# A change to a kernel

A Trainium2 kernel in Tile. Each change is traced through the code before it is run; then its result is given, and at the end why.

## The inputs

The reference program's inputs, by name, type and shape:

~~~text
x: float32 [2, 512, 64, 64]
L0_conv_W_q: float32 [512, 512]
L0_conv_b_q: float32 [512]
L0_conv_W_kv: float32 [512, 1024]
L0_conv_b_kv: float32 [1024]
L0_conv_temperature: float32 [8, 1, 1]
L0_conv_query_embedding: float32 [8, 1, 64]
L0_conv_learnable_tokens: float32 [8, 64, 9]
L0_conv_learnable_bias: float32 [8, 1, 9]
L0_conv_W_sr: float32 [512, 512]
L0_conv_b_sr: float32 [512]
L0_conv_ln_g: float32 [512]
L0_conv_ln_b: float32 [512]
L0_conv_W_proj: float32 [512, 512]
L0_conv_b_proj: float32 [512]
L1_conv_w_q: float32 [512, 512]
L1_conv_w_off1: float32 [64]
L1_conv_b_off1: float32 [64]
L1_conv_w_off2: float32 [2, 64]
L1_conv_w_kv: float32 [1024, 512]
L1_conv_w_out: float32 [512, 512]
L1_conv_b_out: float32 [512]
L2_conv_w1: float32 [32, 512]
L2_conv_b1: float32 [32]
L2_conv_w2: float32 [512, 32]
L2_conv_b2: float32 [512]
L3_conv_Wq: float32 [512, 512]
L3_conv_Wk: float32 [512, 512]
L3_conv_Wv: float32 [512, 512]
L3_conv_Wo: float32 [512, 512]
L3_conv_proj: float32 [256, 64]
~~~

## The kernel

This version passes the check below. Parts that the changes do not touch are left out, as marked.

~~~python
from contextlib import ExitStack
import concourse.bass as bass
import concourse.tile as tile
from concourse import mybir
from concourse._compat import with_exitstack
F32 = mybir.dt.float32
I32 = mybir.dt.int32
AF = mybir.ActivationFunctionType
ALU = mybir.AluOpType
AX = mybir.AxisListType
PSUM = bass.MemoryType.PSUM
P = 128
C = 512
KC = C // P
W = 64
N = W * W
TB = 512
NB = N // TB
NT = TB // P
NH = 8
HD = 64
NK = 256
C_ID, C_GRP, C_MEAN, C_ONE, C_E2, C_TAP, C_Y, C_X, C_MH = (
    0, 128, 256, 384, 512, 514, 540, 572, 573)
C_N = 589
V_BQ, V_BK, V_BSR, V_LNG, V_LNB, V_QE, V_TEMP = 0, 4, 12, 16, 20, 24, 28
V_WOFF, V_BOFF, V_BOUT, V_B2, V_B1, V_LB, V_WOFF2 = 32, 33, 34, 38, 42, 43, 47
V_N = 49
def bcast(ap, axis, n):
    a = ap.unsqueeze(axis)
    shape = list(a.shape)
    shape[axis] = n
    return a.to_broadcast(shape)
class Net:
    def __init__(self, tc, cst, vec):
        self.tc, self.nc = tc, tc.nc
        self.cst, self.vec = cst, vec
        self.ident = cst[:, C_ID:C_ID + P]
        self.grp = cst[:, C_GRP:C_GRP + P]
        self.mean = cst[:, C_MEAN:C_MEAN + P]
        self.one = cst[:, C_ONE:C_ONE + P]
        self.e2 = cst[:, C_E2:C_E2 + 2]
        self.mhalf = cst[:, C_MH:C_MH + 16]
    def group_stats(self, X, sp, pp):
        nc = self.nc
        mv = sp.tile([P, KC, 2], F32, name="gn_mv")
        for kc in range(KC):
            st = sp.tile([P, NB, 6], F32, name="gn_st", bufs=2)
            for b in range(NB):
                nc.vector.bn_stats(st[:, b, :], X[:, kc, b * TB:(b + 1) * TB])
            nc.vector.bn_aggr(mv[:, kc, :], st.rearrange("p b s -> p (b s)"))
        ps = pp.tile([P, TB], F32, name="mm")
        nc.tensor.matmul(ps[:, :KC], self.grp, mv[:, :, 0], start=True, stop=True)
        nmean = sp.tile([P, KC], F32, name="gn_nmean")
        nc.scalar.mul(nmean, ps[:, :KC], -1.0)
        var = sp.tile([P, KC], F32, name="gn_var")
# ... lines 57 to 59 left out
        ps = pp.tile([P, TB], F32, name="mm")
        nc.tensor.matmul(ps[:, :KC], self.grp, var, start=True, stop=True)
        nc.vector.tensor_scalar(var, ps[:, :KC], 1e-5, None, ALU.add)
        rstd = sp.tile([P, KC], F32, name="gn_rstd")
        nc.gpsimd.tensor_tensor(rstd, var, self.mhalf[:, :KC], ALU.pow)
        return nmean, rstd, mv
    def scale_rows(self, w, rstd):
        for kc in range(KC):
            self.nc.vector.tensor_scalar(w[:, kc], w[:, kc], rstd[:, kc:kc + 1], None, ALU.mult)
    def shift_bias(self, dst, w, nmean, pp, add=None):
        nc = self.nc
        oc_n = dst.shape[1]
        ps = pp.tile([P, TB], F32, name="mm")
        for oc in range(oc_n):
            for kc in range(KC):
                nc.tensor.matmul(ps[:, oc:oc + 1], w[:, kc, oc * P:(oc + 1) * P],
                                 nmean[:, kc:kc + 1], start=(kc == 0), stop=(kc == KC - 1))
        if add is None:
            nc.vector.tensor_copy(dst, ps[:, :oc_n])
        else:
            nc.vector.tensor_tensor(dst, ps[:, :oc_n], add, ALU.add)
    def shift_row(self, dst, w, nmean, pp):
        nc = self.nc
        ps = pp.tile([P, TB], F32, name="mm")
        for kc in range(KC):
            nc.tensor.matmul(ps, nmean[:, kc:kc + 1].to_broadcast([P, P]), w[:, kc, :],
                             start=(kc == 0), stop=(kc == KC - 1))
        nc.vector.tensor_copy(dst, ps)
    def project(self, ps, w, X, blk):
        for kc in range(KC):
            self.nc.tensor.matmul(ps, w[:, kc, :], X[:, kc, blk * TB:(blk + 1) * TB],
                                  start=(kc == 0), stop=(kc == KC - 1))
    def head_norm(self, out, raw, sq, sp, pp):
        nc = self.nc
        n = raw.free_size() // P
        ps = pp.tile([P, TB], F32, name="mm")
        for t in range(n):
            nc.tensor.matmul(ps[:, 2 * t:2 * t + 2], sq[:, t * P:(t + 1) * P], self.e2,
                             start=True, stop=True)
        rn = sp.tile([P, 2 * NT], F32, name="hn_rn", bufs=2)
        nc.vector.tensor_scalar(rn[:, :2 * n], ps[:, :2 * n], 1e-24, None, ALU.max)
        nc.gpsimd.tensor_tensor(rn[:, :2 * n], rn[:, :2 * n], self.mhalf[:, :2 * n], ALU.pow)
        re = sp.tile([P, 2 * NT, HD], F32, name="hn_re", bufs=1)
        nc.vector.tensor_copy(re[:, :2 * n], bcast(rn[:, :2 * n], 2, HD))
        ps = pp.tile([P, TB], F32, name="mm")
        for t in range(n):
            nc.tensor.transpose(ps[:, t * P:(t + 1) * P],
                                re[:, 2 * t:2 * t + 2].rearrange("p h c -> p (h c)"), self.ident)
        src = ps[:, :n * P]
        if len(out.shape) == 3:
            src = src.rearrange("p (y x) -> p y x", x=W)
            raw = raw.rearrange("p (y x) -> p y x", x=W)
        nc.vector.tensor_tensor(out, raw, src, ALU.mult)
    def scores(self, pS, q, keys, h):
        lo = h * HD
        for t in range(NT):
            self.nc.tensor.matmul(pS[:, t, :], q[lo:lo + HD, t * P:(t + 1) * P],
                                  keys[lo:lo + HD, :], start=True, stop=True)
    def weighted(self, psO, prob, vals, h, sp, pp):
        nc = self.nc
        pTs = []
        for k2 in range(2):
            pT = sp.tile([P, TB], F32, name="pT", bufs=3)
            pTs.append(pT)
            ps = pp.tile([P, TB], F32, name="mm")
            for t in range(NT):
                nc.tensor.transpose(ps[:, t * P:(t + 1) * P], prob[:, t, k2 * P:(k2 + 1) * P],
                                    self.ident)
            if k2:
                nc.vector.tensor_copy(pT, ps)
            else:
                nc.scalar.copy(pT, ps)
        for k2 in range(2):
            nc.tensor.matmul(psO[h * HD:(h + 1) * HD, :], vals[:, k2, :], pTs[k2],
                             start=(k2 == 0), stop=(k2 == 1))
    def layer0(self, X, Y, sp_scale, tokT, d):
        tc, nc, vec = self.tc, self.nc, self.vec
        with tc.tile_pool(name="l0", bufs=1) as sp:
            xs = sp.tile([P, KC, NK], F32, name="xs")
            with tc.tile_pool(name="l0a", bufs=1) as wp, \
                    tc.tile_pool(name="l0p", bufs=4, space=PSUM) as pp:
                w = wp.tile([P, KC, C], F32, name="w_sr")
                nc.sync.dma_start(w, d["W_sr"].rearrange("(kc p) o -> p kc o", p=P))
                nmean, rstd, _ = self.group_stats(X, sp, pp)
                self.pooled_tokens(X, xs, w, nmean, rstd, wp, pp)
            with tc.tile_pool(name="l0b", bufs=2) as wp, \
                    tc.tile_pool(name="l0s", bufs=2, space=PSUM) as pps, \
                    tc.tile_pool(name="l0m", bufs=3, space=PSUM) as pp, \
                    tc.tile_pool(name="l0o", bufs=1, space=PSUM) as ppo:
                taps = wp.tile([18, 9, P], F32, name="taps", bufs=1)
                nc.sync.dma_start(taps, d["taps"])
                for cc in range(KC):
                    self.local_chunk(X, Y, cc, xs, nmean, rstd, sp_scale, tokT, taps, d,
                                     wp, pps, pp, ppo)
            with tc.tile_pool(name="l0c", bufs=1) as wp, \
                    tc.tile_pool(name="l0q", bufs=4, space=PSUM) as pp:
                w = wp.tile([P, KC, C], F32, name="w_proj")
                nc.sync.dma_start(w, d["W_proj"].rearrange("(kc p) o -> p kc o", p=P))
                pb = wp.tile([1, C], F32, name="pb")
                nc.sync.dma_start(pb, d["bproj_row"])
                for c4 in range(KC):
                    for r in range(8):
                        ps = pp.tile([P, TB], F32, name="mm")
# ... lines 163 to 169 left out
    def pooled_tokens(self, X, xs, w, nmean, rstd, wp, pp):
        nc, vec = self.nc, self.vec
        self.scale_rows(w, rstd)
        bias = wp.tile([P, KC], F32, name="b_sr")
        self.shift_bias(bias, w, nmean, pp, vec[:, V_BSR:V_BSR + KC])
        for blk in range(NB):
            for oc in range(KC):
                ps = pp.tile([P, TB], F32, name="mm")
                self.project(ps, w[:, :, oc * P:(oc + 1) * P], X, blk)
                g = wp.tile([P, TB], F32, name="sr_g", bufs=3)
                nc.scalar.activation(g, ps, AF.Gelu, bias=bias[:, oc:oc + 1])
                h = wp.tile([P, 8, 16], F32, name="sr_h", bufs=3)
                nc.vector.tensor_reduce(h, g.rearrange("p (y b x) -> p y b x", b=16, x=4),
                                        AX.X, ALU.add)
                dst = xs[:, oc, blk * 32:(blk + 1) * 32]
                nc.vector.tensor_reduce(dst.rearrange("p (a b) -> p a b", b=16),
                                        h.rearrange("p (a y) b -> p a b y", y=4), AX.X, ALU.add)
        nc.vector.tensor_scalar(xs, xs, 1.0 / 16, None, ALU.mult)
        ps = pp.tile([P, TB], F32, name="mm")
        for kc in range(KC):
            nc.tensor.matmul(ps[:, :NK], self.mean, xs[:, kc, :], start=(kc == 0),
                             stop=(kc == KC - 1))
        nc.vector.tensor_tensor(xs, xs, bcast(ps[:, :NK], 1, KC), ALU.subtract)
        sq = wp.tile([P, KC, NK], F32, name="ln_sq")
        nc.scalar.activation(sq, xs, AF.Square)
        ps = pp.tile([P, TB], F32, name="mm")
        for t in range(2):
            for kc in range(KC):
                nc.tensor.matmul(ps[:, t:t + 1], sq[:, kc, t * P:(t + 1) * P], self.mean[:, 0:1],
                                 start=(kc == 0), stop=(kc == KC - 1))
        rs = wp.tile([P, 2], F32, name="ln_rs")
        nc.vector.tensor_scalar(rs, ps[:, :2], 1e-5, None, ALU.add)
        nc.gpsimd.tensor_tensor(rs, rs, self.mhalf[:, :2], ALU.pow)
        ps = pp.tile([P, TB], F32, name="mm")
        for t in range(2):
            nc.tensor.matmul(ps[:, t * P:(t + 1) * P], rs[:, t:t + 1].to_broadcast([P, P]),
                             self.ident, start=True, stop=True)
        nc.vector.tensor_tensor(xs, xs, bcast(ps[:, :NK], 1, KC), ALU.mult)
        for kc in range(KC):
            nc.vector.tensor_scalar(xs[:, kc], xs[:, kc], vec[:, V_LNG + kc:V_LNG + kc + 1],
                                    vec[:, V_LNB + kc:V_LNB + kc + 1], ALU.mult, ALU.add)
    def local_chunk(self, X, Y, cc, xs, nmean, rstd, sp_scale, tokT, taps, d, wp, pps, pp, ppo):
        nc, vec = self.nc, self.vec
        c0 = cc * P
        w3 = wp.tile([P, 3, KC, P], F32, name="w3")
        for i, src in enumerate((d["W_q"][:, c0:c0 + P], d["W_kv"][:, c0:c0 + P],
                                 d["W_kv"][:, C + c0:C + c0 + P])):
            nc.sync.dma_start(w3[:, i], src.rearrange("(kc p) o -> p kc o", p=P))
        wq, wk, wv = w3[:, 0], w3[:, 1], w3[:, 2]
        bk = vec[:, V_BK + cc:V_BK + cc + 1]
        ps = pp.tile([P, TB], F32, name="mm")
        for kc in range(KC):
            nc.tensor.matmul(ps[:, :NK], wk[:, kc, :], xs[:, kc, :], start=(kc == 0),
                             stop=(kc == KC - 1))
        kraw = wp.tile([P, TB], F32, name="raw")
        nc.scalar.activation(kraw[:, :NK], ps[:, :NK], AF.Identity, bias=bk)
        ksq = wp.tile([P, TB], F32, name="sq", bufs=1)
        nc.scalar.activation(ksq[:, :NK], ps[:, :NK], AF.Square, bias=bk)
        kp = wp.tile([P, NK], F32, name="kp")
        self.head_norm(kp, kraw[:, :NK], ksq[:, :NK], wp, pp)
        ps = pp.tile([P, TB], F32, name="mm")
        for kc in range(KC):
            nc.tensor.matmul(ps[:, :NK], wv[:, kc, :], xs[:, kc, :], start=(kc == 0),
                             stop=(kc == KC - 1))
        vraw = wp.tile([P, TB], F32, name="raw")
        nc.scalar.activation(vraw[:, :NK], ps[:, :NK], AF.Identity,
                             bias=vec[:, V_BK + KC + cc:V_BK + KC + cc + 1])
        vp = wp.tile([P, 2, P], F32, name="vp")
        ps = pp.tile([P, TB], F32, name="mm")
        for t in range(2):
            nc.tensor.transpose(ps[:, t * P:(t + 1) * P], vraw[:, t * P:(t + 1) * P], self.ident)
        nc.vector.tensor_copy(vp, ps[:, :NK].rearrange("p (t c) -> p t c", t=2))
        for kc in range(KC):
            nc.vector.tensor_scalar(w3[:, :, kc, :], w3[:, :, kc, :], rstd[:, kc:kc + 1], None,
                                    ALU.mult)
        b3 = wp.tile([P, 3], F32, name="b3")
        ps = pp.tile([P, TB], F32, name="mm")
        for i in range(3):
            for kc in range(KC):
                nc.tensor.matmul(ps[:, i:i + 1], w3[:, i, kc, :], nmean[:, kc:kc + 1],
                                 start=(kc == 0), stop=(kc == KC - 1))
        nc.vector.tensor_tensor(b3, ps[:, :3], vec[:, V_BQ:V_BQ + 12].rearrange(
            "p (i c) -> p c i", c=KC)[:, cc, :], ALU.add)
        halo = {}
        def keys(blk):
            kx = wp.tile([P, 10, W + 2], F32, name="kx", bufs=3)
            vx = wp.tile([P, 10, W + 2], F32, name="vx", bufs=3)
            halo[blk] = kx, vx
            ps = pp.tile([P, TB], F32, name="mm")
            self.project(ps, wk, X, blk)
            raw = wp.tile([P, TB], F32, name="raw")
            nc.scalar.activation(raw, ps, AF.Identity, bias=b3[:, 1:2])
            sq = wp.tile([P, TB], F32, name="sq", bufs=1)
            nc.scalar.activation(sq, ps, AF.Square, bias=b3[:, 1:2])
            self.head_norm(kx[:, 1:9, 1:W + 1], raw, sq, wp, pp)
            ps = pp.tile([P, TB], F32, name="mm")
            self.project(ps, wv, X, blk)
            nc.scalar.activation(vx[:, 1:9, 1:W + 1], ps.rearrange("p (y x) -> p y x", x=W),
                                 AF.Identity, bias=b3[:, 2:3])
            for i, t in enumerate((kx, vx)):
                nc.gpsimd.memset(t[:, :, 0:W + 2:W + 1], 0.0)
                if blk == 0:
                    nc.gpsimd.memset(t[:, 0, 1:W + 1], 0.0)
                else:
                    prev = halo[blk - 1][i]
                    nc.gpsimd.tensor_copy(t[:, 0, 1:W + 1], prev[:, 8, 1:W + 1])
                    nc.gpsimd.tensor_copy(prev[:, 9, 1:W + 1], t[:, 1, 1:W + 1])
                if blk == NB - 1:
                    nc.gpsimd.memset(t[:, 9, 1:W + 1], 0.0)
        def attend(blk):
            kx, vx = halo[blk]
            ps = pp.tile([P, TB], F32, name="mm")
            self.project(ps, wq, X, blk)
            raw = wp.tile([P, TB], F32, name="raw")
            nc.scalar.activation(raw, ps, AF.Identity, bias=b3[:, 0:1])
            sq = wp.tile([P, TB], F32, name="sq", bufs=1)
            nc.scalar.activation(sq, ps, AF.Square, bias=b3[:, 0:1])
            qn = wp.tile([P, TB], F32, name="qn", bufs=1)
            self.head_norm(qn, raw, sq, wp, pp)
            qs = wp.tile([P, TB], F32, name="qs")
            nc.vector.tensor_scalar(qs, qn, vec[:, V_QE + cc:V_QE + cc + 1],
                                    sp_scale[:, cc:cc + 1], ALU.add, ALU.mult)
            ps = pp.tile([P, TB], F32, name="mm")
            nc.tensor.matmul(ps[:18, :], tokT[:, cc, :], qn, start=True, stop=True)
            lt = wp.tile([18, TB], F32, name="lt", bufs=1)
            nc.scalar.activation(lt, ps[:18, :], AF.Identity,
                                 bias=vec[:18, V_LB + cc:V_LB + cc + 1])
            ps = pp.tile([P, TB], F32, name="mm")
            for k in range(9):
                dy, dx = divmod(k, 3)
                pr = wp.tile([P, TB], F32, name="prod", bufs=2)
                nc.vector.tensor_tensor(
                    pr.rearrange("p (y x) -> p y x", x=W),
                    qs.rearrange("p (y x) -> p y x", x=W),
                    kx[:, dy:dy + 8, dx:dx + W], ALU.mult)
                nc.tensor.matmul(ps[:18, :], self.cst[:, C_TAP + 8 - k:C_TAP + 26 - k], pr,
                                 start=(k == 0), stop=(k == 8))
            loc = wp.tile([18, TB], F32, name="loc", bufs=1)
            nc.scalar.copy(loc, ps[:18, :])
            ps = pp.tile([P, TB], F32, name="mm")
            for t in range(NT):
                nc.tensor.transpose(ps[:, t * 18:(t + 1) * 18], loc[:, t * P:(t + 1) * P],
                                    self.ident[:18, :18])
            locT = wp.tile([P, NT, 18], F32, name="locT")
            nc.scalar.copy(locT, ps[:, :NT * 18].rearrange("p (t k) -> p t k", k=18))
            psO = ppo.tile([P, TB], F32, name="psO")
            for h in range(2):
                pS = pps.tile([P, NT, NK], F32, name="pS")
                self.scores(pS, qs, kp, h)
                lh = locT[:, :, 9 * h:9 * h + 9]
                nm = wp.tile([P, NT], F32, name="nm")
                nc.vector.tensor_reduce(nm, pS, AX.X, ALU.max, negate=True)
                nl = wp.tile([P, NT], F32, name="nl")
                nc.vector.tensor_reduce(nl, lh, AX.X, ALU.max, negate=True)
                nc.vector.tensor_tensor(nm, nm, nl, ALU.min)
                prob = wp.tile([P, NT, NK], F32, name="prob", bufs=1)
                sm = wp.tile([P, NT], F32, name="sm")
                for t in range(NT):
                    nc.scalar.activation(prob[:, t, :], pS[:, t, :], AF.Exp, bias=nm[:, t:t + 1],
                                         accum_out=sm[:, t:t + 1])
                nc.vector.tensor_tensor(lh, lh, bcast(nm, 2, 9), ALU.add)
# ... lines 331 to 334 left out
                nc.vector.tensor_tensor(lh, lh, bcast(sm, 2, 9), ALU.mult)
                nc.vector.tensor_tensor(prob, prob, bcast(sm, 2, NK), ALU.mult)
                self.weighted(psO, prob, vp[:, :, h * HD:(h + 1) * HD], h, wp, pp)
            ps = pp.tile([P, TB], F32, name="mm")
            for t in range(NT):
                nc.tensor.transpose(ps[:18, t * P:(t + 1) * P], locT[:, t, :], self.ident)
            nc.vector.tensor_tensor(lt, lt, ps[:18, :], ALU.add)
            acc = wp.tile([P, TB], F32, name="acc", bufs=1)
            for k in range(9):
                dy, dx = divmod(k, 3)
                ps = pp.tile([P, TB], F32, name="mm")
                nc.tensor.matmul(ps, taps[:, k, :], lt, start=True, stop=True)
                pr = acc if k == 0 else wp.tile([P, TB], F32, name="prod", bufs=2)
                nc.vector.tensor_tensor(
                    pr.rearrange("p (y x) -> p y x", x=W),
                    vx[:, dy:dy + 8, dx:dx + W],
                    ps.rearrange("p (y x) -> p y x", x=W), ALU.mult)
                if k:
                    nc.gpsimd.tensor_tensor(acc, acc, pr, ALU.add)
            nc.vector.tensor_tensor(Y[:, cc, blk * TB:(blk + 1) * TB], acc, psO, ALU.add)
        keys(0)
        for blk in range(NB):
            if blk + 1 < NB:
                keys(blk + 1)
            attend(blk)
    def layer1(self, X, Y, d):
        tc, nc, vec = self.tc, self.nc, self.vec
        wkv = Y[:, 0, :].rearrange("p (kc o) -> p kc o", kc=KC)
        wo = Y[:, 1, :KC * C].rearrange("p (kc o) -> p kc o", kc=KC)
        nc.sync.dma_start(wkv, d["w_kv1"].rearrange("(kc p) o -> p kc o", p=P))
        nc.sync.dma_start(wo, d["w_out1"].rearrange("(kc p) o -> p kc o", p=P))
        with tc.tile_pool(name="l1", bufs=1) as sp:
            wq = sp.tile([P, KC, C], F32, name="wq1")
            nc.sync.dma_start(wq, d["w_q1"].rearrange("(kc p) o -> p kc o", p=P))
            keys = sp.tile([P, KC, NK], F32, name="keys")
            vals = sp.tile([P, 2, C], F32, name="vals")
            bq = sp.tile([P, KC], F32, name="bq1")
            with tc.tile_pool(name="l1f", bufs=1) as fp:
                feats = fp.tile([P, KC, NK], F32, name="feats")
                with tc.tile_pool(name="l1a", bufs=1) as wp, \
                        tc.tile_pool(name="l1p", bufs=3, space=PSUM) as pp, \
                        tc.tile_pool(name="l1k", bufs=1, space=PSUM) as ppk:
                    grid = wp.tile([P, 2, NK], F32, name="grid")
                    nc.sync.dma_start(grid, d["grid"])
                    nmean, rstd, _ = self.group_stats(X, sp, pp)
                    self.scale_rows(wq, rstd)
                    self.shift_bias(bq, wq, nmean, pp)
                    ycoord, hatx = self.sample_grid(X, wq, bq, grid, wp, pp)
                    self.sample(X, wq, nmean, ycoord, hatx, feats, wp, pp, ppk)
                with tc.tile_pool(name="l1q", bufs=4, space=PSUM) as pp:
                    for oc in range(KC):
                        ps = pp.tile([P, TB], F32, name="mm")
                        for kc in range(KC):
                            nc.tensor.matmul(ps[:, :NK], wkv[:, kc, oc * P:(oc + 1) * P],
                                             feats[:, kc, :], start=(kc == 0),
                                             stop=(kc == KC - 1))
                        nc.vector.tensor_copy(keys[:, oc, :], ps[:, :NK])
                    for t in range(2):
                        ps = pp.tile([P, TB], F32, name="mm")
# ... lines 394 to 398 left out
            with tc.tile_pool(name="l1b", bufs=2) as wp, \
                    tc.tile_pool(name="l1s", bufs=2, space=PSUM) as pps, \
                    tc.tile_pool(name="l1m", bufs=3, space=PSUM) as pp, \
                    tc.tile_pool(name="l1o", bufs=1, space=PSUM) as ppo:
                for blk in range(NB):
                    att = wp.tile([P, KC, TB], F32, name="att")
                    for cc in range(KC):
                        ps = pp.tile([P, TB], F32, name="mm")
                        self.project(ps, wq[:, :, cc * P:(cc + 1) * P], X, blk)
                        q = wp.tile([P, TB], F32, name="q")
                        nc.scalar.activation(q, ps, AF.Identity, bias=bq[:, cc:cc + 1],
                                             scale=HD ** -0.5)
                        psO = ppo.tile([P, TB], F32, name="psO")
                        for h in range(2):
                            pS = pps.tile([P, NT, NK], F32, name="pS")
                            self.scores(pS, q, keys[:, cc, :], h)
                            nm = wp.tile([P, NT], F32, name="nm")
                            nc.vector.tensor_reduce(nm, pS, AX.X, ALU.max, negate=True)
                            prob = wp.tile([P, NT, NK], F32, name="prob")
                            sm = wp.tile([P, NT], F32, name="sm")
                            for t in range(NT):
                                nc.scalar.activation(prob[:, t, :], pS[:, t, :], AF.Exp,
                                                     bias=nm[:, t:t + 1],
                                                     accum_out=sm[:, t:t + 1])
# ... lines 423 to 428 left out
    def add_projected(self, X, w, att, blk, pp, bias=None):
        nc = self.nc
        for oc in range(KC):
            ps = pp.tile([P, TB], F32, name="mm")
            for kc in range(KC):
                nc.tensor.matmul(ps, w[:, kc, oc * P:(oc + 1) * P], att[:, kc, :],
                                 start=(kc == 0), stop=(kc == KC - 1))
            xx = X[:, oc, blk * TB:(blk + 1) * TB]
            if bias is None:
                nc.vector.tensor_tensor(xx, xx, ps, ALU.add)
            else:
                nc.vector.scalar_tensor_tensor(xx, ps, bias[:, oc:oc + 1], xx, ALU.add, ALU.add)
    def sample_grid(self, X, wq, bq, grid, wp, pp):
        nc, vec = self.nc, self.vec
        ycoord = wp.tile([P, NH, NK], F32, name="ycoord")
        hatx = wp.tile([P, NH, NK], F32, name="hatx")
        woff = vec[:, V_WOFF:V_WOFF + 1]
        gb = wp.tile([P, KC], F32, name="gb")
        nc.vector.tensor_scalar(gb, bq, woff, vec[:, V_BOFF:V_BOFF + 1], ALU.mult, ALU.add)
        xneg = wp.tile([P, 1], F32, name="xneg")
        nc.vector.tensor_scalar(xneg, self.cst[:, C_X:C_X + 1], -1.0, None, ALU.mult)
        for cc in range(KC):
            ps = pp.tile([P, TB], F32, name="mm")
# ... lines 452 to 455 left out
            t = wp.tile([P, NK], F32, name="off_t", bufs=2)
            nc.scalar.activation(t, ps[:, :NK], AF.Gelu, bias=gb[:, cc:cc + 1], scale=woff)
            for h in range(2):
                g, lo = 2 * cc + h, h * HD
                ps = pp.tile([P, TB], F32, name="mm")
# ... lines 461 to 465 left out
                xy = wp.tile([P, 2, NK], F32, name="off_xy", bufs=2)
# ... lines 467 to 472 left out
        nc.scalar.activation(hatx, hatx, AF.Abs, bias=xneg)
        nc.scalar.activation(hatx, hatx, AF.Relu, scale=-1.0, bias=1.0)
        return ycoord, hatx
    def sample(self, X, wq, nmean, ycoord, hatx, feats, wp, pp, ppk):
        nc = self.nc
        row = wp.tile([P, C], F32, name="q_row")
        self.shift_row(row, wq, nmean, pp)
        acc = ppk.tile([P, KC, TB], F32, name="acc")
        n_t = N // P
        for t in range(n_t):
            ps = pp.tile([P, TB], F32, name="mm")
# ... lines 484 to 486 left out
            q = wp.tile([P, C], F32, name="q_tok", bufs=2)
            nc.vector.tensor_tensor(q, ps, row, ALU.add)
            wt = wp.tile([P, NH, NK], F32, name="wt", bufs=2)
# ... lines 490 to 499 left out
    def layer2(self, X, Y, d):
        tc, nc, vec = self.tc, self.nc, self.vec
        with tc.tile_pool(name="l2", bufs=1) as sp:
            w1 = sp.tile([P, KC, 32], F32, name="w1")
            nc.sync.dma_start(w1, d["w1"].rearrange("(kc p) e -> p kc e", p=P))
            w2 = sp.tile([32, C], F32, name="w2")
            nc.sync.dma_start(w2, d["w2"])
            with tc.tile_pool(name="l2p", bufs=2, space=PSUM) as pp:
                c0, d0, wts = self.pool_weights(X, w1, w2, sp, pp)
            with tc.tile_pool(name="l2a", bufs=8, space=PSUM) as ppa:
                for cc in range(KC):
                    self.pool_chunk(X, Y, cc, c0, d0, wts, sp, ppa)
    def pool_weights(self, X, w1, w2, sp, pp):
        nc, vec = self.nc, self.vec
        nmean, rstd, mv = self.group_stats(X, sp, pp)
        gap = sp.tile([P, KC], F32, name="gap")
        nc.vector.tensor_tensor(gap, mv[:, :, 0], nmean, ALU.add)
        nc.vector.tensor_tensor(gap, gap, rstd, ALU.mult)
        ps = pp.tile([P, TB], F32, name="mm")
        for kc in range(KC):
            nc.tensor.matmul(ps[:32, :1], w1[:, kc, :], gap[:, kc:kc + 1], start=(kc == 0),
                             stop=(kc == KC - 1))
        mid = sp.tile([32, 1], F32, name="mid")
        nc.scalar.activation(mid, ps[:32, :1], AF.Relu, bias=vec[:32, V_B1:V_B1 + 1])
        ps = pp.tile([P, TB], F32, name="mm")
# ... lines 525 to 527 left out
        s, q, t, fb, fs = (sp.tile([P, KC], F32, name=f"pw_{n}") for n in ("s", "q", "t", "fb", "fs"))
# ... lines 529 to 531 left out
        qi = sp.tile([P, KC], I32, name="pw_qi")
# ... lines 533 to 539 left out
        wts = sp.tile([P, 7, KC], F32, name="pw_w")
# ... lines 541 to 544 left out
        c0 = sp.tile([P, KC], F32, name="pw_c0")
        d0 = sp.tile([P, KC], F32, name="pw_d0")
# ... lines 547 to 553 left out
    def spread_max(self, out, in_, axis):
        nc = self.nc
        if axis == 1:
            a, b, o = in_[:, :W - 2], in_[:, 2:], out[:, 1:W - 1]
            e_in, e_out = in_[:, 1:W - 1:W - 3], out[:, 0:W:W - 1]
        else:
            a, b, o = in_[:, :, :W - 2], in_[:, :, 2:], out[:, :, 1:W - 1]
            e_in, e_out = in_[:, :, 1:W - 1:W - 3], out[:, :, 0:W:W - 1]
        nc.vector.tensor_tensor(o, a, b, ALU.max)
        nc.scalar.copy(e_out, e_in)
    def pool_chunk(self, X, Y, cc, c0, d0, wts, sp, ppa):
# ... lines 565 to 569 left out
        for j in range(1, 7):
# ... lines 571 to 583 left out
            dg = sp.tile([P, P], F32, name="dg", bufs=3)
            nc.vector.tensor_scalar(dg, self.ident, wts[:, j, cc:cc + 1], None, ALU.mult)
            p2 = Y[:, 2 + j % 2, :]
            for b in range(NB):
                if j == 1:
                    acc = ppa.tile([P, TB], F32, name="acc")
# ... lines 590 to 595 left out
    def layer3(self, X, Y, d, dst, after_keys):
        tc, nc, vec = self.tc, self.nc, self.vec
        load = lambda w, name: nc.sync.dma_start(w, d[name].rearrange("(kc p) o -> p kc o", p=P))
        with tc.tile_pool(name="l3", bufs=1) as sp:
            proj = sp.tile([P, NK], F32, name="proj")
            nc.sync.dma_start(proj, d["proj"])
            nc.vector.tensor_scalar(proj, proj, HD ** -0.25, None, ALU.mult)
            e2h = sp.tile([P, 2], F32, name="e2h")
            nc.vector.tensor_scalar(e2h, self.e2, 0.5 * HD ** -0.5, None, ALU.mult)
            ctxm = sp.tile([P, 2, NH, HD], F32, name="ctxm")
            ksum = sp.tile([P, NH, NK], F32, name="ksum")
            with tc.tile_pool(name="l3w", bufs=2) as ww:
                wk = ww.tile([P, KC, C], F32, name="w3")
                load(wk, "Wk3")
                wv = ww.tile([P, KC, C], F32, name="w3")
                load(wv, "Wv3")
                with tc.tile_pool(name="l3a", bufs=1) as wp:
                    diag = wp.tile([P, N // P, NH], F32, name="diag")
                    with tc.tile_pool(name="l3p", bufs=2, space=PSUM) as pps, \
                            tc.tile_pool(name="l3q", bufs=4, space=PSUM) as pp:
                        nmean, rstd, _ = self.group_stats(X, sp, pp)
                        self.feature_keys(X, Y, wk, nmean, rstd, proj, e2h, diag, wp, pps, pp)
                        wq = ww.tile([P, KC, C], F32, name="w3")
                        load(wq, "Wq3")
                        self.context(X, Y, wv, nmean, rstd, proj, diag, ctxm, ksum, wp, pps, pp)
                        wo = ww.tile([P, KC, C], F32, name="w3")
# ... lines 622 to 624 left out
                with tc.tile_pool(name="l3b", bufs=2) as wp, \
                        tc.tile_pool(name="l3s", bufs=2, space=PSUM) as pps, \
                        tc.tile_pool(name="l3m", bufs=3, space=PSUM) as pp, \
                        tc.tile_pool(name="l3o", bufs=1, space=PSUM) as ppo:
                    self.feature_queries(X, wq, wo, nmean, rstd, proj, e2h, ctxm, ksum, dst, wp,
                                         pps, pp, ppo)
    def feature_keys(self, X, Y, wk, nmean, rstd, proj, e2h, diag, wp, pps, pp):
        nc = self.nc
        self.scale_rows(wk, rstd)
        bk = wp.tile([P, KC], F32, name="bk3")
        self.shift_bias(bk, wk, nmean, pp)
        top = wp.tile([P, NH, NB], F32, name="top")
        for blk in range(NB):
            for cc in range(KC):
                ps = pp.tile([P, TB], F32, name="mm")
# ... lines 640 to 644 left out
                for h in range(2):
                    pS = pps.tile([P, NT, NK], F32, name="pS")
                    self.scores(pS, k, proj, h)
                    nc.vector.tensor_reduce(top[:, 2 * cc + h, blk:blk + 1], pS, AX.XY, ALU.max)
        t8 = wp.tile([P, NH], F32, name="top8")
        nc.vector.tensor_reduce(t8, top, AX.X, ALU.max)
        ps = pp.tile([P, TB], F32, name="mm")
        nc.tensor.transpose(ps[:NH, :P], t8, self.ident)
        m8 = wp.tile([NH, 1], F32, name="m8")
        nc.vector.tensor_reduce(m8, ps[:NH, :P], AX.X, ALU.max)
        ps = pp.tile([P, TB], F32, name="mm")
# ... lines 656 to 659 left out
    def half_norms(self, dst, k, e2h, wp, pp):
        nc = self.nc
        sq = wp.tile([P, TB], F32, name="sq", bufs=2)
        nc.gpsimd.tensor_tensor(sq, k, k, ALU.mult)
        ps = pp.tile([P, TB], F32, name="mm")
        for t in range(NT):
            nc.tensor.matmul(ps[:, 2 * t:2 * t + 2], sq[:, t * P:(t + 1) * P], e2h, start=True,
                             stop=True)
        nc.vector.tensor_copy(dst, ps[:, :2 * NT].rearrange("p (t h) -> p t h", h=2))
    def context(self, X, Y, wv, nmean, rstd, proj, diag, ctxm, ksum, wp, pps, pp):
        nc = self.nc
        self.scale_rows(wv, rstd)
        row = wp.tile([P, C], F32, name="v_row")
        self.shift_row(row, wv, nmean, pp)
        acc = wp.tile([HD + 1, NH, NK], F32, name="ctx")
        for blk in range(NB):
            va = wp.tile([P, NT, NH, HD + 1], F32, name="va", bufs=2)
            nc.gpsimd.memset(va[:, :, :, HD:], 1.0)
            for t in range(NT):
                lo = blk * TB + t * P
                ps = pp.tile([P, TB], F32, name="mm")
# ... lines 681 to 685 left out
            for g in range(NH):
                pS = pps.tile([P, NT, NK], F32, name="pS")
                self.scores(pS, Y[:, g // 2, blk * TB:(blk + 1) * TB], proj, g % 2)
                kf = wp.tile([P, NT, NK], F32, name="kf", bufs=2)
# ... lines 690 to 693 left out
                ps = pp.tile([P, TB], F32, name="mm")
# ... lines 695 to 701 left out
        for g in range(NH):
            ps = pp.tile([P, TB], F32, name="mm")
# ... lines 704 to 707 left out
        for i in range(0, NH, 2):
            ps = pp.tile([P, TB], F32, name="mm")
# ... lines 710 to 713 left out
    def feature_queries(self, X, wq, wo, nmean, rstd, proj, e2h, ctxm, ksum, dst, wp, pps, pp, ppo):
        nc = self.nc
        self.scale_rows(wq, rstd)
        bq = wp.tile([P, KC], F32, name="bq3", bufs=1)
        self.shift_bias(bq, wq, nmean, pp)
        for blk in range(NB):
            att = wp.tile([P, KC, TB], F32, name="att", bufs=1)
            for cc in range(KC):
                ps = pp.tile([P, TB], F32, name="mm")
                self.project(ps, wq[:, :, cc * P:(cc + 1) * P], X, blk)
                q = wp.tile([P, TB], F32, name="q")
                nc.scalar.activation(q, ps, AF.Identity, bias=bq[:, cc:cc + 1])
                dq = wp.tile([P, NT, 2], F32, name="dq")
                self.half_norms(dq, q, e2h, wp, pp)
                psO = ppo.tile([P, TB], F32, name="psO")
                for h in range(2):
                    g = 2 * cc + h
                    pS = pps.tile([P, NT, NK], F32, name="pS")
                    self.scores(pS, q, proj, h)
                    nm = wp.tile([P, NT], F32, name="nm")
                    nc.vector.tensor_reduce(nm, pS, AX.X, ALU.max, negate=True)
                    nc.vector.tensor_tensor(nm, nm, dq[:, :, h], ALU.subtract)
                    qf = wp.tile([P, NT, NK], F32, name="qf")
                    sm = wp.tile([P, NT], F32, name="sm")
                    for t in range(NT):
                        nc.scalar.activation(qf[:, t, :], pS[:, t, :], AF.Exp, bias=nm[:, t:t + 1])
                        junk = wp.tile([P, NK], F32, name="junk")
# ... lines 741 to 752 left out
    def softplus(self, sp):
        nc = self.nc
        t = self.vec[:, V_TEMP:V_TEMP + KC]
        out = sp.tile([P, KC], F32, name="softplus")
        with self.tc.tile_pool(name="spl", bufs=1) as tp:
            u, w, e, m = (tp.tile([P, KC], F32, name=f"spl_{i}") for i in "uwem")
# ... lines 759 to 772 left out
def tile_net(ctx: ExitStack, tc: tile.TileContext, d, out, layers=4, batches=2):
    nc = tc.nc
    cp = ctx.enter_context(tc.tile_pool(name="const", bufs=1))
    cst = cp.tile([P, C_N], F32, name="cst")
    nc.sync.dma_start(cst, d["cst"])
    vec = cp.tile([P, V_N], F32, name="vec")
    nc.sync.dma_start(vec, d["vec"])
    tokT = cp.tile([P, KC, 18], F32, name="tokT")
    nc.sync.dma_start(tokT, d["tok"])
    big = [cp.tile([P, KC, N], F32, name=f"big{i}") for i in range(2)]
    net = Net(tc, cst, vec)
    sp_scale = net.softplus(cp)
    def load(X, b):
        src = d["x"][b].rearrange("(kc p) h w -> p kc (h w)", p=P)
        for kc in range(KC):
            nc.sync.dma_start(X[:, kc, :], src[:, kc, :])
    load(big[0], 0)
    for b in range(batches):
        X, Y = big[b % 2], big[(b + 1) % 2]
# ... lines 792 to 804 left out
def arrays_of(i):
# ... lines 806 to 821 left out
    def cols(v):
        return v.reshape(-1, P).T
    vec = np.zeros((P, V_N), f)
# ... lines 825 to 832 left out
    vec[:, V_WOFF] = np.tile(a["L1_conv_w_off1"], 2)
    vec[:, V_BOFF] = np.tile(a["L1_conv_b_off1"], 2)
# ... lines 835 to 838 left out
    vec[:, V_WOFF2:V_WOFF2 + 2] = np.tile(a["L1_conv_w_off2"].T, (2, 1))
    taps = (np.arange(18)[:, None, None]
            == 9 * (p[None, None, :] // HD) + np.arange(9)[None, :, None]).astype(f)
# ... lines 842 to 845 left out
    arrays = {
# ... lines 847 to 854 left out
        "Wo3": a["L3_conv_Wo"], "proj": np.tile(a["L3_conv_proj"].T, (2, 1)),
    }
    return {f"in_{k}": np.ascontiguousarray(v) for k, v in arrays.items()}
def build(arrays, layers=4, batches=2):
    import concourse.bacc as bacc
    nc = bacc.Bacc("TRN2", target_bir_lowering=False, num_devices=1)
    d = {k[3:]: nc.dram_tensor(k, v.shape, mybir.dt.from_np(v.dtype), kind="ExternalInput").ap()
         for k, v in arrays.items()}
    out = nc.dram_tensor("out", (2, C, W, W), F32, kind="ExternalOutput").ap()
    with tile.TileContext(nc) as tc:
        tile_net(tc, d, out, layers=layers, batches=batches)
    return nc
def kernel(**inputs):
    from concourse.bass_utils import run_bass_kernel_spmd
    arrays = arrays_of(inputs)
    r = run_bass_kernel_spmd(build(arrays), [arrays], core_ids=[0])
    return r.results[0]["out"]
~~~

## The check

Each version is built for the chip and then run in the instruction-level simulator with its race detector on. The run must end, and the outputs must be finite and agree with the reference within bounds. A version can fail by a data race, a semaphore race, a deadlock, NaN or inf, wrong values, a read of memory that it has not written, or a refusal by the build. The simulator fills memory that was never written with NaN and refuses most reads of bytes that still belong to an earlier tile. Tile gives a tile its slot at its first write; tiles of one tag take their slots in the order in which the code first writes them, while other ready work may be reordered; a deadlock over slots is found when the kernel is built.

## Change 1, to the kernel above

~~~diff
--- before.py
+++ after.py
@@ -31,6 +31,10 @@
     shape = list(a.shape)
     shape[axis] = n
     return a.to_broadcast(shape)
+def in_turn(*gens):
+    gens = list(gens)
+    while gens:
+        gens = [g for g in gens if next(g, gens) is not gens]
 class Net:
     def __init__(self, tc, cst, vec):
         self.tc, self.nc = tc, tc.nc
@@ -119,7 +123,7 @@
         nc = self.nc
         pTs = []
         for k2 in range(2):
-            pT = sp.tile([P, TB], F32, name="pT", bufs=3)
+            pT = sp.tile([P, TB], F32, name="pT", bufs=2)
             pTs.append(pT)
             ps = pp.tile([P, TB], F32, name="mm")
             for t in range(NT):
@@ -148,9 +152,14 @@
                     tc.tile_pool(name="l0o", bufs=1, space=PSUM) as ppo:
                 taps = wp.tile([18, 9, P], F32, name="taps", bufs=1)
                 nc.sync.dma_start(taps, d["taps"])
+                steps = []
                 for cc in range(KC):
-                    self.local_chunk(X, Y, cc, xs, nmean, rstd, sp_scale, tokT, taps, d,
-                                     wp, pps, pp, ppo)
+                    steps += self.local_chunk(X, Y, cc, xs, nmean, rstd, sp_scale, tokT, taps, d,
+                                              wp, pps, pp, ppo)
+                in_turn(steps[0][0]())
+                for i, (_, attend) in enumerate(steps):
+                    ahead = [steps[i + 1][0]()] if i + 1 < len(steps) else []
+                    in_turn(attend(), *ahead)
             with tc.tile_pool(name="l0c", bufs=1) as wp, \
                     tc.tile_pool(name="l0q", bufs=4, space=PSUM) as pp:
                 w = wp.tile([P, KC, C], F32, name="w_proj")
@@ -211,61 +220,74 @@
     def local_chunk(self, X, Y, cc, xs, nmean, rstd, sp_scale, tokT, taps, d, wp, pps, pp, ppo):
         nc, vec = self.nc, self.vec
         c0 = cc * P
-        w3 = wp.tile([P, 3, KC, P], F32, name="w3")
-        for i, src in enumerate((d["W_q"][:, c0:c0 + P], d["W_kv"][:, c0:c0 + P],
-                                 d["W_kv"][:, C + c0:C + c0 + P])):
-            nc.sync.dma_start(w3[:, i], src.rearrange("(kc p) o -> p kc o", p=P))
-        wq, wk, wv = w3[:, 0], w3[:, 1], w3[:, 2]
-        bk = vec[:, V_BK + cc:V_BK + cc + 1]
-        ps = pp.tile([P, TB], F32, name="mm")
-        for kc in range(KC):
-            nc.tensor.matmul(ps[:, :NK], wk[:, kc, :], xs[:, kc, :], start=(kc == 0),
-                             stop=(kc == KC - 1))
-        kraw = wp.tile([P, TB], F32, name="raw")
-        nc.scalar.activation(kraw[:, :NK], ps[:, :NK], AF.Identity, bias=bk)
-        ksq = wp.tile([P, TB], F32, name="sq", bufs=1)
-        nc.scalar.activation(ksq[:, :NK], ps[:, :NK], AF.Square, bias=bk)
-        kp = wp.tile([P, NK], F32, name="kp")
-        self.head_norm(kp, kraw[:, :NK], ksq[:, :NK], wp, pp)
-        ps = pp.tile([P, TB], F32, name="mm")
-        for kc in range(KC):
-            nc.tensor.matmul(ps[:, :NK], wv[:, kc, :], xs[:, kc, :], start=(kc == 0),
-                             stop=(kc == KC - 1))
-        vraw = wp.tile([P, TB], F32, name="raw")
-        nc.scalar.activation(vraw[:, :NK], ps[:, :NK], AF.Identity,
-                             bias=vec[:, V_BK + KC + cc:V_BK + KC + cc + 1])
-        vp = wp.tile([P, 2, P], F32, name="vp")
-        ps = pp.tile([P, TB], F32, name="mm")
-        for t in range(2):
-            nc.tensor.transpose(ps[:, t * P:(t + 1) * P], vraw[:, t * P:(t + 1) * P], self.ident)
-        nc.vector.tensor_copy(vp, ps[:, :NK].rearrange("p (t c) -> p t c", t=2))
-        for kc in range(KC):
-            nc.vector.tensor_scalar(w3[:, :, kc, :], w3[:, :, kc, :], rstd[:, kc:kc + 1], None,
-                                    ALU.mult)
-        b3 = wp.tile([P, 3], F32, name="b3")
-        ps = pp.tile([P, TB], F32, name="mm")
-        for i in range(3):
+        own, halo, made = {}, {}, {}
+        def setup():
+            w3 = wp.tile([P, 3, KC, P], F32, name="w3")
+            for i, src in enumerate((d["W_q"][:, c0:c0 + P], d["W_kv"][:, c0:c0 + P],
+                                     d["W_kv"][:, C + c0:C + c0 + P])):
+                nc.sync.dma_start(w3[:, i], src.rearrange("(kc p) o -> p kc o", p=P))
+            wk, wv = w3[:, 1], w3[:, 2]
+            bk = vec[:, V_BK + cc:V_BK + cc + 1]
+            ps = pp.tile([P, TB], F32, name="mm")
             for kc in range(KC):
-                nc.tensor.matmul(ps[:, i:i + 1], w3[:, i, kc, :], nmean[:, kc:kc + 1],
-                                 start=(kc == 0), stop=(kc == KC - 1))
-        nc.vector.tensor_tensor(b3, ps[:, :3], vec[:, V_BQ:V_BQ + 12].rearrange(
-            "p (i c) -> p c i", c=KC)[:, cc, :], ALU.add)
-        halo = {}
+                nc.tensor.matmul(ps[:, :NK], wk[:, kc, :], xs[:, kc, :], start=(kc == 0),
+                                 stop=(kc == KC - 1))
+            kraw = wp.tile([P, TB], F32, name="raw")
+            nc.scalar.activation(kraw[:, :NK], ps[:, :NK], AF.Identity, bias=bk)
+            ksq = wp.tile([P, TB], F32, name="sq", bufs=1)
+            nc.scalar.activation(ksq[:, :NK], ps[:, :NK], AF.Square, bias=bk)
+            yield
+            kp = wp.tile([P, NK], F32, name="kp")
+            self.head_norm(kp, kraw[:, :NK], ksq[:, :NK], wp, pp)
+            yield
+            ps = pp.tile([P, TB], F32, name="mm")
+            for kc in range(KC):
+                nc.tensor.matmul(ps[:, :NK], wv[:, kc, :], xs[:, kc, :], start=(kc == 0),
+                                 stop=(kc == KC - 1))
+            vraw = wp.tile([P, TB], F32, name="raw")
+            nc.scalar.activation(vraw[:, :NK], ps[:, :NK], AF.Identity,
+                                 bias=vec[:, V_BK + KC + cc:V_BK + KC + cc + 1])
+            yield
+            vp = wp.tile([P, 2, P], F32, name="vp")
+            ps = pp.tile([P, TB], F32, name="mm")
+            for t in range(2):
+                nc.tensor.transpose(ps[:, t * P:(t + 1) * P], vraw[:, t * P:(t + 1) * P],
+                                    self.ident)
+            nc.vector.tensor_copy(vp, ps[:, :NK].rearrange("p (t c) -> p t c", t=2))
+            for kc in range(KC):
+                nc.vector.tensor_scalar(w3[:, :, kc, :], w3[:, :, kc, :], rstd[:, kc:kc + 1],
+                                        None, ALU.mult)
+            yield
+            b3 = wp.tile([P, 3], F32, name="b3")
+            ps = pp.tile([P, TB], F32, name="mm")
+            for i in range(3):
+                for kc in range(KC):
+                    nc.tensor.matmul(ps[:, i:i + 1], w3[:, i, kc, :], nmean[:, kc:kc + 1],
+                                     start=(kc == 0), stop=(kc == KC - 1))
+            nc.vector.tensor_tensor(b3, ps[:, :3], vec[:, V_BQ:V_BQ + 12].rearrange(
+                "p (i c) -> p c i", c=KC)[:, cc, :], ALU.add)
+            own.update(w3=w3, b3=b3, kp=kp, vp=vp)
+            yield
+        def projected(i, blk):
+            ps = pp.tile([P, TB], F32, name="mm")
+            self.project(ps, own["w3"][:, i], X, blk)
+            raw = wp.tile([P, TB], F32, name="raw")
+            nc.scalar.activation(raw, ps, AF.Identity, bias=own["b3"][:, i:i + 1])
+            sq = wp.tile([P, TB], F32, name="sq", bufs=1)
+            nc.scalar.activation(sq, ps, AF.Square, bias=own["b3"][:, i:i + 1])
+            return raw, sq
         def keys(blk):
             kx = wp.tile([P, 10, W + 2], F32, name="kx", bufs=3)
             vx = wp.tile([P, 10, W + 2], F32, name="vx", bufs=3)
             halo[blk] = kx, vx
-            ps = pp.tile([P, TB], F32, name="mm")
-            self.project(ps, wk, X, blk)
-            raw = wp.tile([P, TB], F32, name="raw")
-            nc.scalar.activation(raw, ps, AF.Identity, bias=b3[:, 1:2])
-            sq = wp.tile([P, TB], F32, name="sq", bufs=1)
-            nc.scalar.activation(sq, ps, AF.Square, bias=b3[:, 1:2])
+            raw, sq = projected(1, blk)
+            yield
+            ps = pp.tile([P, TB], F32, name="mm")
+            self.project(ps, own["w3"][:, 2], X, blk)
+            nc.scalar.activation(vx[:, 1:9, 1:W + 1], ps.rearrange("p (y x) -> p y x", x=W),
+                                 AF.Identity, bias=own["b3"][:, 2:3])
+            yield
             self.head_norm(kx[:, 1:9, 1:W + 1], raw, sq, wp, pp)
-            ps = pp.tile([P, TB], F32, name="mm")
-            self.project(ps, wv, X, blk)
-            nc.scalar.activation(vx[:, 1:9, 1:W + 1], ps.rearrange("p (y x) -> p y x", x=W),
-                                 AF.Identity, bias=b3[:, 2:3])
             for i, t in enumerate((kx, vx)):
                 nc.gpsimd.memset(t[:, :, 0:W + 2:W + 1], 0.0)
                 if blk == 0:
@@ -276,35 +298,40 @@
                     nc.gpsimd.tensor_copy(prev[:, 9, 1:W + 1], t[:, 1, 1:W + 1])
                 if blk == NB - 1:
                     nc.gpsimd.memset(t[:, 9, 1:W + 1], 0.0)
-        def attend(blk):
-            kx, vx = halo[blk]
-            ps = pp.tile([P, TB], F32, name="mm")
-            self.project(ps, wq, X, blk)
-            raw = wp.tile([P, TB], F32, name="raw")
-            nc.scalar.activation(raw, ps, AF.Identity, bias=b3[:, 0:1])
-            sq = wp.tile([P, TB], F32, name="sq", bufs=1)
-            nc.scalar.activation(sq, ps, AF.Square, bias=b3[:, 0:1])
+            yield
+        def prepare(blk):
+            if blk == 0:
+                yield from setup()
+                yield from keys(0)
+            if blk + 1 < NB:
+                yield from keys(blk + 1)
+            kx = halo[blk][0]
+            raw, sq = projected(0, blk)
+            yield
             qn = wp.tile([P, TB], F32, name="qn", bufs=1)
             self.head_norm(qn, raw, sq, wp, pp)
             qs = wp.tile([P, TB], F32, name="qs")
             nc.vector.tensor_scalar(qs, qn, vec[:, V_QE + cc:V_QE + cc + 1],
                                     sp_scale[:, cc:cc + 1], ALU.add, ALU.mult)
+            yield
             ps = pp.tile([P, TB], F32, name="mm")
             nc.tensor.matmul(ps[:18, :], tokT[:, cc, :], qn, start=True, stop=True)
-            lt = wp.tile([18, TB], F32, name="lt", bufs=1)
+            lt = wp.tile([18, TB], F32, name="lt")
             nc.scalar.activation(lt, ps[:18, :], AF.Identity,
                                  bias=vec[:18, V_LB + cc:V_LB + cc + 1])
             ps = pp.tile([P, TB], F32, name="mm")
             for k in range(9):
                 dy, dx = divmod(k, 3)
-                pr = wp.tile([P, TB], F32, name="prod", bufs=2)
+                pr = wp.tile([P, TB], F32, name="prod", bufs=3)
                 nc.vector.tensor_tensor(
                     pr.rearrange("p (y x) -> p y x", x=W),
                     qs.rearrange("p (y x) -> p y x", x=W),
                     kx[:, dy:dy + 8, dx:dx + W], ALU.mult)
                 nc.tensor.matmul(ps[:18, :], self.cst[:, C_TAP + 8 - k:C_TAP + 26 - k], pr,
                                  start=(k == 0), stop=(k == 8))
-            loc = wp.tile([18, TB], F32, name="loc", bufs=1)
+                if k % 3 == 2:
+                    yield
+            loc = wp.tile([18, TB], F32, name="loc", tag="prod", bufs=3)
             nc.scalar.copy(loc, ps[:18, :])
             ps = pp.tile([P, TB], F32, name="mm")
             for t in range(NT):
@@ -312,16 +339,22 @@
                                     self.ident[:18, :18])
             locT = wp.tile([P, NT, 18], F32, name="locT")
             nc.scalar.copy(locT, ps[:, :NT * 18].rearrange("p (t k) -> p t k", k=18))
+            made[blk] = qs, lt, locT
+            yield
+        def attend(blk):
+            qs, lt, locT = made.pop(blk)
+            vx = halo[blk][1]
             psO = ppo.tile([P, TB], F32, name="psO")
             for h in range(2):
                 pS = pps.tile([P, NT, NK], F32, name="pS")
-                self.scores(pS, qs, kp, h)
+                self.scores(pS, qs, own["kp"], h)
                 lh = locT[:, :, 9 * h:9 * h + 9]
                 nm = wp.tile([P, NT], F32, name="nm")
                 nc.vector.tensor_reduce(nm, pS, AX.X, ALU.max, negate=True)
                 nl = wp.tile([P, NT], F32, name="nl")
                 nc.vector.tensor_reduce(nl, lh, AX.X, ALU.max, negate=True)
                 nc.vector.tensor_tensor(nm, nm, nl, ALU.min)
+                yield
                 prob = wp.tile([P, NT, NK], F32, name="prob", bufs=1)
                 sm = wp.tile([P, NT], F32, name="sm")
                 for t in range(NT):
@@ -334,29 +367,30 @@
                 nc.vector.reciprocal(sm, sm)
                 nc.vector.tensor_tensor(lh, lh, bcast(sm, 2, 9), ALU.mult)
                 nc.vector.tensor_tensor(prob, prob, bcast(sm, 2, NK), ALU.mult)
-                self.weighted(psO, prob, vp[:, :, h * HD:(h + 1) * HD], h, wp, pp)
+                yield
+                self.weighted(psO, prob, own["vp"][:, :, h * HD:(h + 1) * HD], h, wp, pp)
+                yield
             ps = pp.tile([P, TB], F32, name="mm")
             for t in range(NT):
                 nc.tensor.transpose(ps[:18, t * P:(t + 1) * P], locT[:, t, :], self.ident)
             nc.vector.tensor_tensor(lt, lt, ps[:18, :], ALU.add)
+            yield
             acc = wp.tile([P, TB], F32, name="acc", bufs=1)
             for k in range(9):
                 dy, dx = divmod(k, 3)
                 ps = pp.tile([P, TB], F32, name="mm")
                 nc.tensor.matmul(ps, taps[:, k, :], lt, start=True, stop=True)
-                pr = acc if k == 0 else wp.tile([P, TB], F32, name="prod", bufs=2)
+                pr = acc if k == 0 else wp.tile([P, TB], F32, name="prod", bufs=3)
                 nc.vector.tensor_tensor(
                     pr.rearrange("p (y x) -> p y x", x=W),
                     vx[:, dy:dy + 8, dx:dx + W],
                     ps.rearrange("p (y x) -> p y x", x=W), ALU.mult)
                 if k:
                     nc.gpsimd.tensor_tensor(acc, acc, pr, ALU.add)
+                if k % 3 == 2:
+                    yield
             nc.vector.tensor_tensor(Y[:, cc, blk * TB:(blk + 1) * TB], acc, psO, ALU.add)
-        keys(0)
-        for blk in range(NB):
-            if blk + 1 < NB:
-                keys(blk + 1)
-            attend(blk)
+        return [(lambda b=b: prepare(b), lambda b=b: attend(b)) for b in range(NB)]
     def layer1(self, X, Y, d):
         tc, nc, vec = self.tc, self.nc, self.vec
         wkv = Y[:, 0, :].rearrange("p (kc o) -> p kc o", kc=KC)
~~~

### Trace

1. The hunks in order.
- `in_turn` is new plain Python that advances generators round-robin.
- `weighted`: tag `pT` goes from 3 bufs to 2 (used by layer 0, and apparently by layer 1 in left-out lines).
- `layer0`: all four `local_chunk` calls now return steps; `prepare` of step i+1 is interleaved with `attend` of step i.
- `local_chunk`: setup becomes a generator, and `w3`, `b3`, `kp`, `vp` pass through `own`. `projected` is a helper for `raw` and `sq`.
- `keys`: the v projection moves before `head_norm`, with yields between.
- `prepare`: takes the first half of the old `attend`. `lt` goes 1 to 2 bufs, `prod` 2 to 3, and `loc` joins tag `prod`.
- `attend`: reads `made`, yields between parts, and has `prod` at 3.

2. Python control flow. `next(g, gens) is not gens` reads the enclosing `gens`, which is still the old list while the comprehension runs. A yield gives None, so the generator stays; exhaustion gives the list itself, so it drops. Each generator therefore runs to its end. There are 4 × 8 = 32 steps. `steps[0][0]()` completes alone, then i=0 runs attend(0) with prepare(1). At i=31 `ahead` is empty. `lambda b=b` binds the block, and `own`, `halo`, `made` belong to one call, so chunks do not mix.

3. Names before use. `own.update(...)` comes before the last yield of `setup`, and `yield from setup()` finishes before `keys(0)`. `made[blk]` is set before the last yield of `prepare(blk)`, and `in_turn` exhausts that generator before the next round calls `made.pop(blk)`. The index order of `projected` matches the old biases: i=1 is key, i=0 is query, and `own["w3"][:, 2]` with `b3[:, 2:3]` is value. Every name has its writer first.

4. Does the halo still arrive in time? `prepare(3)` runs `keys(4)`, which writes row 9 of kx3 and vx3 and row 0 of kx4 and vx4. The tap loop of `prepare(3)` then reads kx3 rows dy..dy+7, at most row 9. attend(3) reads vx3 later still. For block 7, `keys(7)` zeroes row 9; for block 0, `keys(0)` zeroes row 0. Columns 0 and 65 come from the memset with step W+1 = 65. All 10 × 66 elements are written before a read in code order, and Tile adds the waits for these recorded accesses.

5. Are three slots enough for `vx`? In the middle round attend(3) reads vx3 while prepare(4) uses vx4 and writes vx5: three live, and vx2 ended with attend(2). At the chunk edge, attend(7) holds old vx7 while the next chunk writes new vx0 and vx1: again three. Old vx6 ended with attend(6), in the previous round. For `kx`, prepare(4) needs kx4 and kx5, and kx3 was last touched in prepare(3). The count is exact and sufficient.

6. Other tiles that cross the pipeline. In round i, `qs`, `lt` and `locT` are live for i and being made for i+1: two of two bufs. The third comes in round i+1, after attend(i) has ended in code. Across a chunk edge `kp` and `vp` are live for the old chunk's attend(7) and the new setup: two of two. `w3` and `b3` of the old chunk are last read in prepare(7). `qn` with one buf is last read by the `tokT` matmul of its own prepare, before another is written.

7. Tiles held over a yield inside one generator. `raw` (2 bufs), `sq` (1) and `hn_re` (1) are used only by prepare code, which is serial: in `keys` sq is written, the v projection makes no sq, and `head_norm` reads it before `projected(0, blk)` writes the next. `setup` likewise reads ksq before `keys` starts. `nm`, `sm`, `pS`, `prob`, `acc` and `psO` are used only by attend code, whose order is unchanged. None of these gains a competitor.

8. `pT` with 2 bufs: `weighted` fills pT0 and pT1, then the two matmuls read them. Two are live at most. The next call's pT0 comes after the first matmul has read the old one, and that matmul depends on nothing in the next call.

9. `prod` with 3 bufs: each `pr` in prepare is read by its matmul before any yield; each `pr` in attend is read by the gpsimd add before a yield; `loc` is copied and transposed within one segment. At a first write no earlier `prod` tile has a later reader in the code. The 18-partition `loc` has the same 2048 bytes per partition, and only its 18 written partitions are read.

10. PSUM tag `mm`, 3 bufs, is the sharpest place. `ps` of the tap sum starts at k=0 and is read by `nc.scalar.copy(loc, ps[:18, :])` after three yields. In the middle round it is live across attend segments 7, 8 and 9, which first-write 1 + 3 + 3 = 7 `mm` tiles. Would the third of those need the held slot? Under fixed rotation it would, and the held tile's last reader is later in code order and needs products whose `prod` tiles are first written after the one made from that third tile: a cycle. The language takes a slot from a free pool, with first writes per tag in order. The held tile occupies one, leaving two for tiles each consumed inside its own segment. At every first write at most one other `mm` tile has a later accessor in the code, so a free slot must appear.

11. Can reordering of other work still block? Consider the earliest unissued instruction in code order. Slots of its tag are held only by earlier tiles, and by steps 5 to 10 fewer than `bufs` of those have later accessors. It can therefore always proceed, so mixed tags make no cycle.

12. PSUM banks and accumulation. `pS` takes 4096 bytes, two banks, times two = 4; `mm` 3; `psO` 1: total 8. The tap group keeps its own bank while interleaved matmuls go to others. The Trainium skill's PSUM page says the first matmul's flag clears bits over its own bank × written quadrants only, so an interleaved `start=True` elsewhere does not disturb the open sum. In `psO`, h=0 writes partitions 0–63 and h=1 writes 64–127: different quadrants, as before.

13. Space in layer 0, bytes per partition: `pT` −2048, `lt` +2048, `prod` +2048, separate `loc` −2048: net 0. Layer 1 does not grow. No operand changes engine or memory, and the gpsimd operations still touch SBUF only.

14. Left-out lines: part of attend's softmax sum and the end of `layer0` are not shown; the diff does not alter them. Arithmetic is unchanged and only issue order moved. The riskiest access is attend's `mm` allocation while the tap sum is open; free-pool allocation with one held tile of three closes it. The remaining risk is a deadlock there if slots rotated strictly. The forecast is that the version passes.

Verdict before the run: it passes the check (chance of passing: 84 in 100).

### Result

The version passed the check.

## Why change 1 passed

A near version deadlocked:

~~~text
DeadlockException: Deadlock detected!
Tile w3_4348 (needed by I-4349, InstDMACopy from kernel.py::228) is waiting for a slot of tag 'w3' (without tag= or offset=, a tile's tag is its name) of pool 'l0b' (bufs=2); all of that tag's slots are held by w3_2387, w3_545.
Tile sq_657 (needed by I-658, InstActivation from kernel.py::277) is waiting for a slot of tag 'sq' (without tag= or offset=, a tile's tag is its name) of pool 'l0b' (bufs=1); all of that tag's slots are held by sq_646.
If the tiles on a line above must be live at the same time, raise bufs= for their tag or give some of them another tag.
  line 904, in kernel: r = run_bass_kernel_spmd(build(arrays), [arrays], core_ids=[0])
[cut]
~~~

From that version to this one:

~~~diff
--- before.py
+++ after.py
@@ -304,9 +304,9 @@
                 yield from setup()
                 yield from keys(0)
-            raw, sq = projected(0, blk)
-            yield
             if blk + 1 < NB:
                 yield from keys(blk + 1)
             kx = halo[blk][0]
+            raw, sq = projected(0, blk)
+            yield
             qn = wp.tile([P, TB], F32, name="qn", bufs=1)
             self.head_norm(qn, raw, sq, wp, pp)
~~~

The tightest place is tag `sq`, with `bufs=1`, written by every call of `projected` and read later, in `head_norm`. The passing order runs `yield from keys(blk + 1)` to its end first, so `self.head_norm(kx[:, 1:9, 1:W + 1], raw, sq, wp, pp)` has read the key `sq` before `raw, sq = projected(0, blk)` writes the query one. That one is read by `self.head_norm(qn, raw, sq, wp, pp)` before any other.

The near version called `projected(0, blk)` before `keys(blk + 1)`. The query `sq` still had its reader ahead when the keys wrote theirs. The message shows this: `sq_657` waits while `sq_646` holds the only slot. Likely the cycle closes through tag `mm`: the matmul that would free `sq_646` writes an `mm` tile placed in code after the key `head_norm`'s tile, which needs `sq_657`. The `w3_4348` line is likely a consequence: the third chunk's load waits on two chunks whose work cannot finish.

The rule comes from the slot statement under "The check" and from the message: a tag's tiles get slots in code order of first writes, so a new tile must not precede the last reader of the one holding the only slot if that reader in turn waits for work behind the new tile, as here likely through tag `mm`. The same count holds for the tap sum: one open `mm` tile of three.

The trace in hindsight. Step 7 decided it: it names the single `sq` buffer and the order key write, key `head_norm`, then `projected(0, blk)`, exactly what the near version broke. Recounted: 32 steps; 1 + 3 + 3 = 7 `mm` tiles made in `attend` while the tap sum is open; three live `vx` tiles; 8 PSUM banks; a net space change of 0 bytes. Step 10 rested on the free-pool reading of slots and ranked that place as riskiest; the pass settles that the open tap sum does not deadlock in this build. The pass also agrees with step 8's count that two `pT` buffers are enough. The left-out softmax lines of step 14 are unchanged by the diff. No run on a chip is recorded.

To carry over. When straight code is split into interleaved generators in Tile, check for each single-buffer tag, such as `sq`, that the last reader of one tile stands in code before the first write of the next, within one generator as well as across two.
